# A change to a kernel

A Trainium2 kernel in Tile for eight cores. Each change is traced through the code before it is run; then its result is given, and at the end why.

## The inputs

From the reference program:

~~~python
kernel_name = 'mk_sandwich_d1_jaxref_r4_2019e7'
~~~

The reference program's inputs, by name, type and shape, before any split over the cores:

~~~text
L0_attn_x: bfloat16 [4, 1024, 512]
L0_attn_w_qkv: bfloat16 [1536, 512]
L0_attn_b_qkv: bfloat16 [1536]
L0_attn_w_out: bfloat16 [512, 512]
L0_attn_b_out: bfloat16 [512]
L0_ffn_router_weight: bfloat16 [8, 512]
L0_ffn_gate_up_proj: bfloat16 [8, 704, 512]
L0_ffn_down_proj: bfloat16 [8, 512, 352]
L0_ffn_sh_gate_w: bfloat16 [1408, 512]
L0_ffn_sh_up_w: bfloat16 [1408, 512]
L0_ffn_sh_down_w: bfloat16 [512, 1408]
L0_ffn_shared_gate_w: bfloat16 [1, 512]
~~~

## The kernel

This version passes the check below. Parts that the changes do not touch are left out, as marked.

~~~python
import math
import ml_dtypes
import numpy as np
from concourse import bass, mybir
from concourse.libnrt import PhysicalAddress, get_dma_mask_from_physical, logical_to_physical_core_id
ALL = ("core_a", "core_b", "hbm")
BF = mybir.dt.bfloat16
HF = mybir.dt.float16
F32 = mybir.dt.float32
U32 = mybir.dt.uint32
I32 = mybir.dt.int32
ACT = mybir.ActivationFunctionType
ALU = mybir.AluOpType
AX = mybir.AxisListType
RG = [list(range(8))]
EPS = 1e-5
CAP = 160
NQ = 8 * CAP // 128
NO = 7
EARLY = 7
ROW = 516
FAR = 1 << 20
def input_shard_spec():
    return {
        "L0_attn_x": (("core_a", "core_b"), "hbm", None),
        "L0_ffn_gate_up_proj": (ALL, None, None),
        "L0_ffn_down_proj": (ALL, None, None),
        "L0_ffn_sh_gate_w": (ALL, None),
        "L0_ffn_sh_up_w": (ALL, None),
        "L0_ffn_sh_down_w": (ALL, None),
    }
def _consts():
    n_h = 16
    start = 2.0 ** (-(2.0 ** (-(math.log2(n_h) - 3))))
    slope = np.array([start ** (i + 1) for i in range(n_h)], dtype=np.float64)
    lam = np.exp(-slope)
    pos = np.arange(128, dtype=np.float64)
    diff = pos[None, :] - pos[:, None]
    mask = np.zeros((128, 4, 4, 128))
    qdec = np.zeros((128, 4, 128))
    lamn = np.zeros((128, 4, 4, 32))
    kdec = np.zeros((128, 16))
    for g in range(4):
        for j in range(4):
            h = 4 * g + j
            mask[:, j, g, :] = np.where(diff >= 0, lam[h] ** np.maximum(diff, 0), 0.0)
            qdec[32 * j : 32 * j + 32, g, :] = lam[h] ** (pos + 1.0)
            kdec[:, h] = lam[h] ** (127.0 - pos)
            for n in range(4):
                lamn[32 * j : 32 * j + 32, n, g, :] = lam[h] ** (128.0 * n)
    hf = np.float16
    ident_h = np.eye(128).astype(hf)
    upper = (pos[:, None] < pos[None, :]).astype(hf)
    ones_h = np.ones((128, 128), hf)
    hfc = np.concatenate(
        [ident_h, qdec.reshape(128, 512).astype(hf), upper, ones_h, mask.reshape(128, 2048).astype(hf)], axis=1
    )
    bfc = np.eye(128).astype(ml_dtypes.bfloat16)
    odd = np.zeros((128, 8))
    odd[:, 1::2] = 1.0
    iota8 = np.tile(np.arange(8.0), (128, 1))
    e = np.arange(8)
    tri = np.tile(((e[None, :] < e[:, None]) * 128.0).reshape(1, 64), (128, 1))
    thr = np.tile(CAP + np.arange(4) * 128.0, (128, 1))
    jv = np.tile(np.arange(8.0) * 128.0, (128, 1))
    first = np.tile(np.arange(8.0) * CAP, (128, 1))
    late = np.tile(128.0 * NQ - CAP - CAP * np.arange(8.0), (128, 1))
    fc = np.concatenate([lamn.reshape(128, 512), kdec, odd, iota8, tri, thr, jv, first, late], axis=1).astype(np.float32)
    pair = (np.arange(2)[None, :, None] * 512 + np.arange(4)[None, None, :] * 128 + np.arange(128)[:, None, None])
    pair = pair.reshape(128, 8).astype(np.uint32)
    init = np.zeros((128, ROW // 2), np.uint32)
    init[:, 256] = FAR
    return hfc, bfc, fc, pair, init
def kernel(tc, ins, outs):
    nc = tc.nc
    PE = mybir.EngineType.PE
    out = outs[0]
    x = ins["L0_attn_x"]
    hfc_np, bfc_np, fc_np, pair_np, init_np = _consts()
    hfc_d = nc.inline_tensor(hfc_np, name="hfc")
    bfc_d = nc.inline_tensor(bfc_np, name="bfc")
    fc_d = nc.inline_tensor(fc_np, name="fc")
    pair_d = nc.inline_tensor(pair_np, name="pairc")
    init_d = nc.inline_tensor(init_np, name="initc")
    hS = nc.dram_tensor("hS", [(NQ + NO) * 128, ROW], HF)
    yD = nc.dram_tensor("yD", [1024, 512], BF)
    with (
        tc.sbuf_pool(name="per", bufs=1) as per,
        tc.sbuf_pool(name="wk", bufs=2) as wk,
        tc.psum_pool(name="ps", bufs=4) as ps,
    ):
        att_cm = tc.sbuf_pool(name="att", bufs=1)
        att = att_cm.__enter__()
        pid = nc.vector.partition_id()
        def psum(shape, dt, name):
            return ps.tile(shape, dt, tag="ps", name=name)
        def psum2(shape, dt, name):
            return ps.tile(shape, dt, tag="sc", name=name)
        order = tc.manual_schedule()
        order.__enter__()
        xs = per.tile([128, 4, 512], BF, tag="xs", name="xs")
        xv = x[:, :, :].rearrange("a (t p) h -> p (a t) h", p=128)
        nc.sync.dma_start(out=xs[:, 0:1], in_=xv[:, 0:1])
        nc.scalar.dma_start(out=xs[:, 1:2], in_=xv[:, 1:2])
        nc.sync.dma_start(out=xs[:, 2:4], in_=xv[:, 2:4])
        hfc = per.tile([128, 2944], HF, name="hfc_s")
        nc.scalar.dma_start(out=hfc[:, 0:128], in_=hfc_d[:, 0:128])
        b12 = att.tile([12, 128], BF, name="b12")
        nc.scalar.dma_start(out=b12[:], in_=ins["L0_attn_b_qkv"][:].rearrange("(a b) -> a b", a=12))
        bfc = per.tile([128, 128], BF, name="bfc_s")
        nc.scalar.dma_start(out=bfc[:], in_=bfc_d[:, :])
        wqkv = per.tile([128, 4, 1536], BF, tag="wqkv", name="wqkv")
        for part in (1, 2, 0):
            sl = slice(part * 512, part * 512 + 512)
            nc.sync.dma_start_transpose(out=wqkv[:, :, sl], in_=ins["L0_attn_w_qkv"][sl, :])
        vbias = att.tile([128, 512], BF, name="vbias")
        nc.sync.dma_start(out=vbias[:], in_=ins["L0_attn_b_qkv"][1024:1536].unsqueeze(0).broadcast_to([128, 512]))
        fc = per.tile([128, 512 + 16 + 8 + 8 + 64 + 4 + 8 + 8 + 8], F32, name="fc_s")
        nc.sync.dma_start(out=fc[:], in_=fc_d[:, :])
        m_gu = att.tile([128, 4, 2, 176], BF, name="m_gu")
        nc.sync.dma_start_transpose(out=m_gu[:, :, 0, :], in_=ins["L0_ffn_sh_gate_w"][:, :])
        nc.sync.dma_start_transpose(out=m_gu[:, :, 1, :], in_=ins["L0_ffn_sh_up_w"][:, :])
        m_egu = att.tile([128, 4, 704], BF, name="m_egu")
        nc.sync.dma_start_transpose(out=m_egu[:], in_=ins["L0_ffn_gate_up_proj"][0, :, :])
        nc.sync.dma_start(out=hfc[:, 896:2944], in_=hfc_d[:, 896:2944])
        m_sd = per.tile([128, 11, 64], BF, name="m_sd")
        nc.sync.dma_start_transpose(out=m_sd[:], in_=ins["L0_ffn_sh_down_w"][:, :])
        wout = att.tile([128, 4, 512], BF, name="wout")
        nc.sync.dma_start_transpose(out=wout[:], in_=ins["L0_attn_w_out"][:, :])
        nc.sync.dma_start(out=hfc[:, 128:896], in_=hfc_d[:, 128:896])
        rwn = att.tile([9, 512], BF, name="rwn")
        nc.sync.dma_start(out=rwn[0:8, :], in_=ins["L0_ffn_router_weight"][:, :])
        nc.sync.dma_start(out=rwn[8:9, :], in_=ins["L0_ffn_shared_gate_w"][:, :])
        obias = att.tile([1, 512], BF, name="obias")
        nc.sync.dma_start(out=obias[:], in_=ins["L0_attn_b_out"][:].rearrange("(a b) -> a b", a=1))
        pairt = per.tile([128, 8], U32, name="pairt")
        nc.sync.dma_start(out=pairt[:], in_=pair_d[:, :])
        initt = att.tile([128, ROW // 2], U32, name="initt")
        nc.sync.dma_start(out=initt[:], in_=init_d[:, :])
        ednat = att.tile([128, 4, 352], BF, name="ednat")
        nc.sync.dma_start(
            out=ednat[:], in_=ins["L0_ffn_down_proj"][0, :, :].rearrange("(a p) i -> p a i", p=128)
        )
        nc.sync.dma_start(
            out=hS[:, :].rearrange("(j p) r -> p j r", p=128),
            in_=initt[:].bitcast(HF).unsqueeze(1).broadcast_to([128, NQ + NO, ROW]),
        )
        ident = hfc[:, 0:128]
        qdec = hfc[:, 128:640].rearrange("p (g c) -> p g c", g=4)
        upper = hfc[:, 640:768]
        ones_h = hfc[:, 768:896]
        mask = hfc[:, 896:2944].rearrange("p (a b) -> p a b", a=4)
        lamn = fc[:, 0:512]
        kdec = fc[:, 512:528]
        oddt = fc[:, 528:536]
        iota8 = fc[:, 536:544]
        tri = fc[:, 544:608].rearrange("p (a b) -> p a b", a=8)
        thr = fc[:, 608:612]
        jv = fc[:, 612:620]
        first = fc[:, 620:628]
        late = fc[:, 628:636]
        neghalf = per.tile([128, 4], F32, name="neghalf")
        nc.gpsimd.memset(neghalf[:], -0.5)
        ones = per.tile([1, 128], BF, name="ones")
        nc.gpsimd.memset(ones[:], 1.0)
        bd = att.tile([128, 4, 4, 128], HF, name="bd")
        nc.gpsimd.memset(bd[:], 0.0)
        sloc = att.tile([128, 5, 128], F32, name="sloc")
        nc.gpsimd.memset(sloc[:, 0, :], 0.0)
# ... lines 170 to 173 left out
        a_gu = per.tile([128, 8, 8, 176], BF, name="a_gu")
        a_egu = per.tile([128, 8, 4, 704], BF, name="a_egu")
        a_ed = per.tile([128, 8, 3, 512], BF, name="a_ed")
        a_st = per.tile([128, 8, 128], HF, name="a_st")
        m_st = per.tile([128, 128], HF, name="m_st")
        def rstd_of(var, rstd, k):
            ve = wk.tile([128, k], F32, tag=f"ve{k}", name="ve")
            nc.vector.tensor_scalar_add(ve[:], var, EPS)
            nc.gpsimd.tensor_tensor(out=rstd, in0=ve[:], in1=neghalf[:, 0:k], op=ALU.pow)
        def stats(src, mv):
            st = wk.tile([128, 6], F32, tag="st", name="st", bufs=4)
            nc.vector.bn_stats(out=st[:], in_=src)
            nc.vector.bn_aggr(out=mv, in_=st[:])
        u = per.tile([128, 4, 512], HF, name="u")
        sh2 = per.tile([128, 4], F32, name="sh2")
        hT = per.tile([128, 4, 512], HF, name="hT")
        rw_s = per.tile([128, 4, 16], BF, name="rw_s")
        gate = per.tile([128, 4], F32, name="gate")
        posu = per.tile([128, 2, 4], U32, name="posu")
        ej = per.tile([1, 16], I32, name="ej")
        if True:
            zk = att.tile([128, 2 * 4 * ROW], HF, tag="zk", name="zk")
            zT = zk[:, 0:2048].rearrange("p (a b) -> p a b", a=4)
            kd = zk[:, 2048:4096].rearrange("p (a b) -> p a b", a=4)
            mv1 = att.tile([128, 4, 2], F32, name="mv1")
            rs1 = att.tile([128, 4], F32, name="rs1")
            zs = []
            def znorm(t):
                z = wk.tile([128, 512], HF, tag="z", name="z", bufs=4)
                nc.vector.tensor_scalar(
                    out=z[:], in0=xs[:, t, :], scalar1=mv1[:, t, 0:1], scalar2=rs1[:, t : t + 1],
                    op0=ALU.subtract, op1=ALU.mult,
                )
                zs.append(z)
# ... lines 208 to 224 left out
            def bcast(k, dst, src, pattern, cc=cc, sems=sems):
                inc = cc.remote_dma_broadcast_einops(dst, src, remote_sem=sems[k], repeat=pattern)
                cc.wait_inc(sems[k], inc, acquire=[dst])
            bt = psum2([128, 12], BF, "bt")
            nc.tensor.transpose(bt[:], b12[:], bfc[0:12, 0:12])
            bcol = att.tile([128, 12], F32, name="bcol")
            nc.scalar.copy(bcol[:], bt[:])
            def ztrans(t):
                tp = psum([128, 4, 128], HF, "tp")
                for hc in range(4):
                    nc.tensor.transpose(tp[:, hc, :], zs[t][:, hc * 128 : hc * 128 + 128], ident)
                if t < 3:
                    nc.scalar.copy(zT[:, :, t * 128 : t * 128 + 128], tp[:])
                else:
                    nc.vector.tensor_copy(zT[:, :, t * 128 : t * 128 + 128], tp[:])
            qT = att.tile([128, 4, 512], HF, name="qT")
            qdT = att.tile([128, 4, 512], HF, name="qdT")
            kT = att.tile([128, 4, 512], HF, name="kT")
            vv = att.tile([128, 4, 512], HF, name="vv")
            def kproj(g, half):
                ts = slice(half * 256, half * 256 + 256)
                pk = psum2([128, 256], F32, "pk")
                for hc in range(4):
                    nc.tensor.matmul(
                        pk[:], wqkv[:, hc, 512 + g * 128 : 640 + g * 128], zT[:, hc, ts], start=hc == 0, stop=hc == 3
                    )
                nc.scalar.activation(kT[:, g, ts], pk[:], ACT.Identity, bias=bcol[:, 4 + g : 5 + g])
# ... lines 252 to 261 left out
            def vproj(t):
                pv = psum([128, 512], F32, "pv")
                for hc in range(4):
                    nc.tensor.matmul(
                        pv[:], zT[:, hc, t * 128 : t * 128 + 128], wqkv[:, hc, 1024:1536], start=hc == 0, stop=hc == 3
                    )
                nc.vector.tensor_tensor(out=vv[:, t, :], in0=pv[:], in1=vbias[:], op=ALU.add)
            def kdecay(n):
                tk = psum2([128, 16, 32], HF, "tk")
                for g in range(4):
                    nc.tensor.transpose(
                        tk[:, 4 * g : 4 * g + 4, :].rearrange("p a b -> p (a b)"), kT[:, g, n * 128 : n * 128 + 128], ident
                    )
                nc.vector.tensor_tensor(
                    out=kd[:, n, :].rearrange("p (h d) -> p h d", h=16),
                    in0=tk[:],
                    in1=kdec.unsqueeze(2).broadcast_to([128, 16, 32]),
                    op=ALU.mult,
                )
            def qproj(g, half):
                ts = slice(half * 256, half * 256 + 256)
                pq = psum([128, 256], F32, "pq")
                for hc in range(4):
                    nc.tensor.matmul(
                        pq[:], wqkv[:, hc, g * 128 : g * 128 + 128], zT[:, hc, ts], start=hc == 0, stop=hc == 3
                    )
                nc.scalar.activation(qT[:, g, ts], pq[:], ACT.Identity, bias=bcol[:, g : g + 1])
            def qdecay(half):
                ts = slice(half * 256, half * 256 + 256)
                for g in range(4):
                    nc.vector.tensor_tensor(
                        out=qdT[:, g, ts].rearrange("p (n c) -> p n c", n=2),
                        in0=qT[:, g, ts].rearrange("p (n c) -> p n c", n=2),
                        in1=qdec[:, g : g + 1, :].broadcast_to([128, 2, 128]),
                        op=ALU.mult,
                    )
            par = att.tile([128, 1], F32, name="par")
            nc.vector.tensor_copy(par[:], oddt[:, bass.ds(pid, 1)])
            lamp = att.tile([128, 512], HF, name="lamp")
            nc.vector.tensor_scalar_mul(lamp[:], lamn, par[:])
            tmps = {}
            def uproj(n):
                up = psum([128, 4, 32], F32, "up")
                for h in range(16):
                    hs = slice(h * 32, h * 32 + 32)
                    j = h % 4
                    nc.tensor.matmul(up[32 * j : 32 * j + 32, h // 4, :], kd[:, n, hs], vv[:, n, hs], start=True, stop=True)
                upv = up[:].rearrange("p g d -> p (g d)")
                if n:
                    nc.vector.tensor_add(sloc[:, n + 1, :] if n < 3 else m_st[:], tmps[n][:], upv)
                else:
                    nc.vector.tensor_copy(sloc[:, 1, :], upv)
            def decay(n):
                tmps[n] = wk.tile([128, 128], F32, tag="stmp", name="stmp")
                nc.vector.tensor_mul(tmps[n][:], sloc[:, n, :], lamn[:, 128:256])
# ... lines 317 to 329 left out
            mvo = att.tile([128, 4, 2], F32, name="mvo")
            r2 = att.tile([128, 4], F32, name="r2")
            r3 = att.tile([128, 4], F32, name="r3")
            raws = {}
            sTms, oaccs, aTs, pos_ = {}, {}, {}, {}
            def fill(bank, k):
                for _ in range(k):
                    nc.tensor.matmul(bank, wout[:, 0, 0:128], wout[:, 0, :], start=True, stop=True, skip_group_check=True)
            def mask_mul(n, j):
                eng = nc.gpsimd if n == 2 and j == 2 or n == 1 and j == 3 else nc.vector
                src = raws[n, j][:] if (n, j) in raws else scs[n][j][:].rearrange("p g c -> p (g c)")
                eng.tensor_tensor(out=sTms[n][:, j, :], in0=src, in1=mask[:, j, :], op=ALU.mult)
            def raw_copy(n, j):
                raw = raws[n, j] = att.tile([128, 512], HF, tag="raw", name="raw", bufs=8)
                nc.scalar.copy(raw[:], scs[n][j][:].rearrange("p g c -> p (g c)"))
            scs = {}
            def scores(n, direct=False, copies=True):
                cs = slice(n * 128, n * 128 + 128)
                if n < 2:
                    sTm = sTms[n] = att.tile([128, 4, 512], HF, name=f"sTm{n}")
                else:
                    if n == 2:
                        sTms["late"] = per.tile([128, 2, 4, 512], HF, tag="wqkv", name="sTm_late")
                    sTm = sTms[n] = sTms["late"][:, n - 2]
                sc = scs[n] = [psum2([128, 4, 128], F32, f"sc{j}") for j in range(4)]
                for j in range(4):
# ... lines 356 to 358 left out
                for j in range(4 if copies else 0):
                    src = sc[j][:].rearrange("p g c -> p (g c)")
                    if direct and j == 0:
                        nc.vector.tensor_tensor(out=sTm[:, j, :], in0=src, in1=mask[:, j, :], op=ALU.mult)
                    else:
                        raw_copy(n, j)
                        mask_mul(n, j)
            def intra_bank(n, k):
                oaccs[n] = psum([128, 4, 128], F32, "oacc")
                fill(oaccs[n][:].rearrange("p g c -> p (g c)"), k)
# ... lines 369 to 382 left out
            def states():
                carry = att.tile([128, 4, 128], HF, name="carry")
                nc.vector.tensor_tensor(
                    out=carry[:], in0=a_st[:, bass.ds(pid & 6, 1), :].broadcast_to([128, 4, 128]),
                    in1=lamp[:].rearrange("p (n f) -> p n f", n=4), op=ALU.mult,
                )
                tot = att.tile([128, 4, 128], HF, name="tot")
# ... lines 390 to 395 left out
            def inter(n):
                cs = slice(n * 128, n * 128 + 128)
                for g in range(4):
                    nc.tensor.matmul(
                        oaccs[n][:, g, :], bd[:, n, g, :], qdT[:, g, cs], start=False, stop=g == 3, skip_group_check=True
                    )
            def inter_copy(n):
                aT = aTs[n] = att.tile([128, 4, 128], HF, tag="aT", name="aT", bufs=2)
                nc.scalar.copy(aT[:], oaccs[n][:])
            sto = {}
            def po_bank(t, k):
                po = pos_[t] = psum([128, 512], F32, "po") if t < 2 else psum2([128, 512], F32, "po")
                fill(po[:], k)
            def proj(t, k=0):
                if t not in pos_:
                    po_bank(t, k)
                po = pos_[t]
                nc.tensor.matmul(po[:], ones[:], obias[:], start=True, stop=False)
                for g in range(4):
                    nc.tensor.matmul(po[:], aTs[t][:, g, :], wout[:, g, :], start=False, stop=g == 3)
            def rsqrt(dst, var):
                rstd_of(var, dst, 1)
            def bs_o(t):
                sto[t] = wk.tile([128, 6], F32, tag="st", name="st", bufs=4)
                nc.vector.bn_stats(out=sto[t][:], in_=pos_[t][:])
            def ag_o(t):
                nc.vector.bn_aggr(out=mvo[:, t, :], in_=sto[t][:])
                rsqrt(r2[:, t : t + 1], mvo[:, t, 1:2])
            su = att.tile([128, 4], F32, name="su")
            ssu = att.tile([128, 4], F32, name="ssu")
            mu = att.tile([128, 4], F32, name="mu")
            m2 = att.tile([128, 4], F32, name="m2")
            def mk_u(t):
                nc.vector.scalar_tensor_tensor(
                    out=u[:, t, :], in0=pos_[t][:], scalar=r2[:, t : t + 1], in1=xs[:, t, :],
                    op0=ALU.mult, op1=ALU.add, accum_out=su[:, t : t + 1],
                )
                sq = wk.tile([128, 512], HF, tag="z", name="sq", bufs=4)
                nc.scalar.activation(
                    sq[:], u[:, t, :], ACT.Square, scale=512.0 ** -0.5, accum_out=ssu[:, t : t + 1]
                )
            def mean_u(t):
                c = slice(t, t + 1)
                nc.vector.tensor_scalar_mul(mu[:, c], su[:, c], 1.0 / 512)
                nc.vector.tensor_scalar(
                    out=m2[:, c], in0=mu[:, c], scalar1=mu[:, c], scalar2=EPS, op0=ALU.mult, op1=ALU.subtract
                )
            def var_u(t):
                c = slice(t, t + 1)
                nc.vector.tensor_sub(m2[:, c], ssu[:, c], m2[:, c])
                nc.gpsimd.tensor_tensor(out=r3[:, c], in0=m2[:, c], in1=neghalf[:, c], op=ALU.pow)
            def norm(t):
                nc.vector.tensor_scalar(
                    out=hrow[:, 0, t, 0:512], in0=u[:, t, :], scalar1=mu[:, t : t + 1], scalar2=r3[:, t : t + 1],
                    op0=ALU.subtract, op1=ALU.mult,
                )
            def htrans(t, both=False):
                tp2 = psum([128, 4, 128], HF, "tp2")
                for hc in range(4):
                    nc.tensor.transpose(tp2[:, hc, :], hrow[:, 0, t, hc * 128 : hc * 128 + 128], ident)
                m = 2 if both else 4
                nc.scalar.copy(hT[:, 0:m, t * 128 : t * 128 + 128], tp2[:, 0:m])
                if both:
                    nc.vector.tensor_copy(hT[:, m:4, t * 128 : t * 128 + 128], tp2[:, m:4])
            def fill_ps(k):
                fill(psum([128, 512], F32, "idle")[:], k)
# ... lines 462 to 464 left out
            def gu_mm(half, b, mid=None, bank=psum2):
                if not acts:
                    acts.append(per.tile([128, 11, 512], BF, tag="wqkv", name="act"))
# ... lines 468 to 478 left out
            def gu_post(half, b):
                ts = slice(half * 256, half * 256 + 256)
                pg, pu = gus[half, b]
                sg = gu_silu(half, b)
                nc.vector.tensor_mul(acts[0][:, b, ts], pu[:], sg[:])
            def gu_silu(half, b):
                if (half, b) not in sgs:
                    if not half or b < EARLY:
                        sg = wk.tile([128, 256], BF, tag="sg", name="sg", bufs=2)
                    else:
                        sg = ffn.tile([128, 256], BF, tag="sg", name="sg", bufs=4)
                    sgs[half, b] = sg
                    nc.scalar.activation(sg[:], gus[half, b][0][:], ACT.Silu)
                return sgs[half, b]
            def gu_evac(half, b):
                pg, pu = gus[half, b]
                sg = gus[half, b] = att.tile([128, 2, 256], BF, tag="raw", name="sgu", bufs=8)
                nc.scalar.activation(sg[:, 0], pg[:], ACT.Silu)
                nc.scalar.copy(sg[:, 1], pu[:])
            def gu_mul(half, b):
                ts = slice(half * 256, half * 256 + 256)
                sg = gus[half, b]
                nc.vector.tensor_mul(acts[0][:, b, ts], sg[:, 0], sg[:, 1])
            def shared_gu(half, lo, hi):
                for b in range(lo, hi):
                    gu_mm(half, b)
                    gu_post(half, b)
            m_eds = []
            def own_down(b):
                if not b:
                    m_eds.append(per.tile([128, 3, 512], BF, tag="xs", name="m_ed"))
                m_ed = m_eds[0]
                lo = (0, 128, 224)[b]
                td = psum([128, 4, 128], BF, "td")
                for a in range(4):
                    nc.tensor.transpose(td[:, a, :], ednat[:, a, lo : lo + 128], bfc[:])
                nc.scalar.copy(m_ed[:, b, :], td[:].rearrange("p a b -> p (a b)"))
                if b == 2:
                    nc.vector.memset(m_ed[0:32, 2, :], 0.0)
            def router_w():
                rT = psum([128, 4, 16], BF, "rT")
                for hc in range(4):
                    nc.tensor.transpose(rT[:, hc, 0:9], rwn[:, hc * 128 : hc * 128 + 128], bfc[0:9, 0:9])
                nc.scalar.copy(rw_s[:, :, 0:9], rT[:, :, 0:9])
            hrow_t = att.tile([128, 2 * 4 * ROW], HF, tag="zk", name="hrow")
# ... lines 524 to 585 left out
            ag_o(2)
            htrans(1)
            proj(3, 1)
            mk_u(2)
            mean_u(2)
            bs_o(3)
            ag_o(3)
            var_u(2)
            gu_mm(0, 0)
            gu_evac(0, 0)
            mk_u(3)
            mean_u(3)
            norm(2)
            gu_mm(0, 1)
            gu_evac(0, 1)
            gu_mm(0, 2)
            htrans(2)
            var_u(3)
            gu_evac(0, 2)
            lg = psum([128, 4, 16], F32, "lg")
            ls = att.tile([128, 4, 16], F32, name="ls")
            mx = att.tile([128, 4, 8], F32, name="mx")
            mi = att.tile([128, 4, 8], U32, name="mi")
            def logits(lo, hi):
                for t in range(lo, hi):
                    for hc in range(4):
                        nc.tensor.matmul(
                            lg[:, t, 0:9], hT[:, hc, t * 128 : t * 128 + 128], rw_s[:, hc, 0:9],
                            start=hc == 0, stop=hc == 3,
                        )
            def picks(lo, hi):
                nc.vector.tensor_copy(ls[:, lo:hi, 0:8], lg[:, lo:hi, 0:8])
                for t in range(lo, hi):
                    nc.vector.max(out=mx[:, t, :], in_=ls[:, t, 0:8])
                for t in range(lo, hi):
                    nc.vector.max_index(out=mi[:, t, :], in_max=mx[:, t, :], in_values=ls[:, t, 0:8])
            oh = att.tile([128, 2, 4, 8], F32, name="oh")
            ms = att.tile([128, 4, 8], HF, name="ms")
            rkf = att.tile([128, 4, 8], F32, name="rkf")
            base2 = att.tile([128, 8], F32, name="base2")
            cmp_ = att.tile([128, 8, 4], F32, name="cmp_")
            ntl = att.tile([128, 8], F32, name="ntl")
            cs_ = att.tile([128, 8, 9], F32, name="cs_")
            nc.gpsimd.tensor_copy(cs_[:, :, 8:9], late.unsqueeze(2))
            base = att.tile([128, 8], F32, name="base")
            slot = att.tile([128, 4, 8], F32, name="slot")
            prod = att.tile([128, 2, 4, 8], F32, name="prod")
            def bc48(v):
                return v.unsqueeze(1).broadcast_to([128, 4, 8])
            norm(3)
            htrans(3)
            logits(0, 3)
            picks(0, 3)
            gu_mm(0, 3, lambda: logits(3, 4))
            for t in range(4):
                nc.gpsimd.tensor_copy(hrow[:, 1, t, 0:512], hrow[:, 0, t, 0:512])
            picks(3, 4)
            dm = att.tile([128, 4], F32, name="dm")
            th = att.tile([128, 4], F32, name="th")
            nc.vector.tensor_sub(dm[:], mx[:, :, 0], mx[:, :, 1])
            nc.scalar.activation(th[:], dm[:], ACT.Tanh, scale=0.5)
            gth = att.tile([128, 4], F32, name="gth")
            nc.scalar.activation(gth[:], lg[:, :, 8], ACT.Tanh, scale=0.5)
            nc.vector.tensor_tensor(
                out=oh[:],
                in0=iota8.unsqueeze(1).unsqueeze(1).broadcast_to([128, 2, 4, 8]),
                in1=mi[:, :, 0:2].rearrange("p t k -> p k t").unsqueeze(3).broadcast_to([128, 2, 4, 8]),
                op=ALU.is_equal,
            )
            nc.vector.tensor_add(ms[:], oh[:, 0], oh[:, 1])
            rk = psum([128, 8, 8], F32, "rk")
            rkv = rk[:].rearrange("p a b -> p (a b)")
            msv = ms[:].rearrange("p a b -> p (a b)")
            tt = psum([128, 8], F32, "tt")
            def ranks():
                for t in range(4):
                    nc.tensor.matmul(tt[:], ones_h, ms[:, t, :], start=t == 0, stop=t == 3)
                nc.tensor.matmul(rkv[:, 0:32], upper, msv, start=True, stop=False, skip_group_check=True)
                for q in range(1, 4):
                    nc.tensor.matmul(
                        rkv[:, 8 * q : 32], ones_h, msv[:, 0 : 32 - 8 * q], start=False, stop=q == 3, skip_group_check=True
                    )
            for k, half in enumerate((0.5, -0.5)):
                nc.vector.tensor_scalar(
                    out=hrow[:, k, :, 514:516], in0=th[:].unsqueeze(2).broadcast_to([128, 4, 2]), scalar1=half, scalar2=0.5,
                    op0=ALU.mult, op1=ALU.add,
                )
            gu_mm(0, 4, ranks)
            gu_evac(0, 3)
            for b in range(4, 6):
                gu_evac(0, b)
                if b < 5:
                    gu_mm(0, b + 1)
            nc.vector.tensor_tensor(
                out=cmp_[:], in0=tt[:].unsqueeze(2).broadcast_to([128, 8, 4]),
                in1=thr.unsqueeze(1).broadcast_to([128, 8, 4]), op=ALU.is_gt,
            )
            nc.vector.tensor_reduce(out=ntl[:], in_=cmp_[:], axis=AX.X, op=ALU.add)
            nc.vector.tensor_tensor(out=rkf[:], in0=rk[:, 0:4, :], in1=bc48(first), op=ALU.add)
            nc.vector.tensor_tensor(out=cs_[:, :, 0:8], in0=tri, in1=ntl[:].unsqueeze(1).broadcast_to([128, 8, 8]), op=ALU.mult)
            nc.vector.tensor_reduce(out=base2[:], in_=cs_[:], axis=AX.X, op=ALU.add)
            nc.vector.scalar_tensor_tensor(
                out=slot[:], in0=rk[:, 0:4, :], scalar=CAP - 0.5, in1=bc48(base2[:]), op0=ALU.is_gt, op1=ALU.mult
            )
            nc.vector.tensor_add(slot[:], slot[:], rkf[:])
            nc.vector.tensor_tensor(
                out=prod[:].rearrange("p k t e -> p k (t e)"),
                in0=oh[:].rearrange("p k t e -> p k (t e)"),
                in1=slot[:].rearrange("p t e -> p (t e)").unsqueeze(1).broadcast_to([128, 2, 32]),
                op=ALU.mult,
            )
            with nc.allow_low_precision(reason="one integer and seven zeros"):
                nc.vector.tensor_reduce(
                    out=posu[:].rearrange("p k t -> p (k t)"), in_=prod[:].rearrange("p k t e -> p (k t) e"),
                    axis=AX.X, op=ALU.add,
                )
            scat = []
            for t in range(4):
                for k in range(2):
                    i = nc.gpsimd.indirect_dma_start(
                        out=hS[:, :],
                        out_offset=bass.IndirectOffsetOnAxis(ap=posu[:, k, t : t + 1], axis=0),
                        in_=hrow[:, k, t, :],
                        in_offset=None,
                    )
                    for p in scat:
                        tc.declare_no_dep(i.ins, p.ins, reason="slots are unique")
                    scat.append(i)
            ende = att.tile([1, 8], F32, name="ende")
            ecmp = att.tile([1, 8, 8], F32, name="ecmp")
            ejf = att.tile([1, 16], F32, name="ejf")
            v = nc.vector
            small = [
                lambda: v.scalar_tensor_tensor(
                    out=sh2[:], in0=mvo[:, :, 0], scalar=-1.0, in1=r2[:], op0=ALU.mult, op1=ALU.mult
                ),
                lambda: v.tensor_scalar(out=gate[:], in0=gth[:], scalar1=0.5, scalar2=0.5, op0=ALU.mult, op1=ALU.add),
                lambda: v.tensor_sub(base[0:1], base2[0:1], late[0:1]),
                lambda: v.scalar_tensor_tensor(
                    out=ende[:], in0=ntl[0:1], scalar=128.0, in1=base[0:1], op0=ALU.mult, op1=ALU.add
                ),
                lambda: v.tensor_reduce(out=ejf[:, 8:9], in_=ntl[0:1], axis=AX.X, op=ALU.add),
                lambda: v.tensor_tensor(
                    out=ecmp[:], in0=ende[:].unsqueeze(1).broadcast_to([1, 8, 8]),
                    in1=jv[0:1].unsqueeze(2).broadcast_to([1, 8, 8]), op=ALU.is_le,
                ),
                lambda: v.tensor_reduce(out=ejf[:, 0:8], in_=ecmp[:], axis=AX.X, op=ALU.add),
                lambda: v.tensor_scalar_min(ejf[:, 0:8], ejf[:, 0:8], 7.0),
                lambda: v.tensor_copy(ej[:, 0:9], ejf[:, 0:9]),
            ]
            for b in range(6, 11):
                gu_mm(0, b)
                gu_evac(0, b)
                gu_mul(0, 2 * b - 12)
                gu_mul(0, 2 * b - 11)
                if 7 <= b < 10:
                    own_down(b - 7)
            for b in range(EARLY):
                gu_mm(1, b)
                if not b:
                    gu_mul(0, 10)
                gu_post(1, b)
                for f in small[2 * b : 2 * b + 2] if b < EARLY - 1 else small[2 * b :]:
                    f()
            order.__exit__(None, None, None)
        cc_cm.__exit__(None, None, None)
        att_cm.__exit__(None, None, None)
        ffn_cm = tc.sbuf_pool(name="ffn", bufs=1, reuse_waits="tile")
        ffn = ffn_cm.__enter__()
        a_sd = ffn.tile([128, 11, 8, 64], BF, name="a_sd")
        if True:
            act = acts[0]
            XT = ffn.tile([128, 4, NQ * 128], HF, name="XT")
            ids = ffn.tile([128, NQ, 4], HF, name="ids")
            wts = ffn.tile([128, NQ, 1], F32, name="wts")
            tick = ffn.tile([1, 4], HF, name="tick")
            parts = (0, 160, 640, 1280)
            slots = hS[0 : NQ * 128, 512:516].rearrange("(s q c) r -> q c s r", s=2, q=4)
            for q in range(3):
                lo, hi = parts[q : q + 2]
                nc.sync.dma_start_transpose(out=XT[:, :, lo:hi], in_=hS[lo:hi, 0:512])
            nc.sync.dma_start(
                out=ids[:, 0:8, :], in_=hS[0 : NQ * 128, 512:516].rearrange("(e c) r -> c e r", e=8)[0:128]
            )
            for q in range(4):
                nc.sync.dma_start(out=ids[32 * q : 32 * q + 32, 8:10, :], in_=slots[q, 128:160])
            _, (nlate,) = nc.values_load_multi_w_load_instructions(
                ej[0:1, 8:9], min_val=0, max_val=NO,
                skip_runtime_bounds_check_because="8 experts with at most 512 of 1024 pairs",
            )
            def segments(j):
                if j < 8:
                    return [(0, 128, j, 0)]
                return [(32 * q, 32, 4 * (j - 8) + q, 128) for q in range(4)]
            def expert_act(eg, eu):
                es = ffn.tile([128, 352], BF, tag="esl", name="es")
                nc.scalar.activation(es[:], eg[:], ACT.Silu)
                at = ffn.tile([128, 352], BF, tag="atl", name="at")
                nc.vector.tensor_mul(at[:], eu[:], es[:])
                return at
            aT2s = {}
            def gate_up(e):
                eg = psum2([128, 3, CAP], F32, "eg")
                eu = psum2([128, 3, CAP], F32, "eu")
                for dst, off in ((eg, 0), (eu, 352)):
                    for b, lo in enumerate((0, 128, 224)):
                        for hc in range(4):
                            nc.tensor.matmul(
                                dst[:, b, :], a_egu[:, e, hc, off + lo : off + lo + 128],
                                XT[:, hc, e * CAP : (e + 1) * CAP], start=hc == 0, stop=hc == 3,
                            )
                es = ffn.tile([128, 3, CAP], BF, tag="es", name="es", bufs=3)
                nc.scalar.activation(es[:], eg[:], ACT.Silu)
                aT2s[e] = ffn.tile([128, 3, CAP], BF, tag="aT2", name="aT2", bufs=8)
                nc.vector.tensor_mul(aT2s[e][:], eu[:], es[:])
            def at_transposed(at):
                ap_ = psum([128, 3, 128], BF, "ap_")
                for b, lo in enumerate((0, 128, 224)):
                    nc.tensor.transpose(ap_[:, b, :], at[:, lo : lo + 128], bfc[:])
                aT2 = ffn.tile([128, 3, 128], BF, tag="aT2l", name="aT2")
                nc.vector.tensor_copy(aT2[:], ap_[:])
                return aT2
            yscat = []
            Y = ffn.tile([128, 2, 4, 512], BF, name="Y")
            yv = yD[:, :].rearrange("(k t p) h -> p k t h", k=2, p=128)
            def store_y(py, id_col, wt, late="", bufs=6):
                ys = ffn.tile([128, 512], BF, tag="ys" + late, name="ys", bufs=bufs)
                nc.scalar.activation(ys[:], py[:], ACT.Identity, scale=wt)
                return nc.gpsimd.indirect_dma_start(
                    out=yD[:, :],
                    out_offset=bass.IndirectOffsetOnAxis(ap=id_col.bitcast(U32), axis=0),
                    in_=ys[:],
                    in_offset=None,
                    bounds_check=1023,
                    oob_is_err=False,
                )
            def down(j):
                py = psum([128, 512], F32, "py")
                for b in range(3):
                    for p0, m, e, c0 in segments(j):
                        nc.tensor.matmul(
                            py[p0 : p0 + m, :], aT2s[e][:, b, c0 : c0 + m], a_ed[:, e, b, :],
                            start=b == 0, stop=b == 2, skip_group_check=True,
                        )
                i = store_y(py, ids[:, j, 0:2], wts[:, j])
                for p in yscat:
                    tc.declare_no_dep(i.ins, p.ins, reason="pair rows are unique, and none of chunk 0 past the whole tiles")
                yscat.append(i)
            def late_tile(k):
                rows = slice((NQ + k) * 128, (NQ + k) * 128 + 128)
                _, (e,) = nc.values_load_multi_w_load_instructions(
                    ej[0:1, k : k + 1], engines=[PE], min_val=0, max_val=7,
                    skip_runtime_bounds_check_because="ej counts experts and is clamped to 7",
                )
                xr = ffn.tile([128, 512], HF, tag="xr", name="xr")
                nc.sync.dma_start(out=xr[:], in_=hS[rows, 0:512])
                idk = ffn.tile([128, 4], HF, tag="idk", name="idk")
                nc.sync.dma_start(out=idk[:], in_=hS[rows, 512:516])
                wk1 = ffn.tile([128, 1], F32, tag="wk1", name="wk1")
                nc.vector.tensor_copy(wk1[:], idk[:, 2:3])
                xp = psum([128, 4, 128], HF, "xp")
                for hc in range(4):
                    nc.tensor.transpose(xp[:, hc, :], xr[:, hc * 128 : hc * 128 + 128], ident)
                xt = ffn.tile([128, 4, 128], HF, tag="xt", name="xt")
                nc.vector.tensor_copy(xt[:], xp[:])
                eg = psum([128, 352], F32, "eg")
                eu = psum([128, 352], F32, "eu")
                for dst, lo in ((eg, 0), (eu, 352)):
                    for hc in range(4):
                        nc.tensor.matmul(
                            dst[:], xt[:, hc, :], a_egu[:, bass.ds(e, 1), hc, lo : lo + 352], start=hc == 0, stop=hc == 3
                        )
                aT2 = at_transposed(expert_act(eg, eu))
                py = psum([128, 512], F32, "py")
                for b in range(3):
                    nc.tensor.matmul(py[:], aT2[:, b, :], a_ed[:, bass.ds(e, 1), b, :], start=b == 0, stop=b == 2)
                store_y(py, idk[:, 0:2], wk1[:], "l", 1)
            pfs = {}
            def shared_down(t, lo=0, hi=11):
                if lo == 0:
                    pfs[t] = psum2([128, 512], F32, "pf")
                for b in range(lo, hi):
                    nc.tensor.matmul(
                        pfs[t][:], act[:, b, t * 128 : t * 128 + 128], a_sd[:, b].rearrange("p r k -> p (r k)"),
                        start=b == 0, stop=b == 10,
                    )
            def load_y():
                for t in range(1, 4):
                    nc.sync.dma_start(out=Y[:, :, t, :], in_=yv[:, :, t, :])
            def pair_sum(t):
                nc.vector.tensor_add(Y[:, 0, t], Y[:, 0, t], Y[:, 1, t])
            vs = {}
            def combine(t):
                vs[t] = ffn.tile([128, 512], F32, tag="v", name="v", bufs=2)
                nc.vector.scalar_tensor_tensor(
                    out=vs[t][:], in0=pfs[t][:], scalar=gate[:, t : t + 1], in1=Y[:, 0, t], op0=ALU.mult, op1=ALU.add
                )
            tail = tc.manual_schedule(engines={PE, mybir.EngineType.Activation, mybir.EngineType.DVE})
            tail.__enter__()
            if True:
                gate_up(0)
                for q in range(3):
                    nc.gpsimd.tensor_copy(tick[:, q : q + 1], XT[0:1, 0, parts[q] : parts[q] + 1])
                cc2 = tc.collective(replica_groups=RG, shared_outs=[a_ed[:], a_sd[:], tick[:]], sems=2)
                cc = cc2.__enter__()
                bcast(1, a_ed[:], m_eds[0][:], "R p a k -> S p R a k", cc, cc.sems)
                bcast(0, a_sd[:], m_sd[:], "R p a k -> S p a R k", cc, cc.sems)
                cc2.__exit__(None, None, None)
                for j in range(1, 8):
                    gate_up(j)
                    if 3 <= j < 7:
                        nc.scalar.activation(u[:, j - 3, :], u[:, j - 3, :], ACT.Identity, bias=sh2[:, j - 3 : j - 2])
                nc.vector.tensor_copy(wts[:], ids[:, :, 2:3])
                for j in range(NQ):
                    down(j)
                    if j == 7:
                        i = nc.sync.dma_start(out=Y[:, :, 0, :], in_=yv[:, :, 0, :])
                        yscat.append(i)
                load_y()
                shared_down(0)
                shared_down(1, 0, 2)
            with tc.If(nlate > 0):
                for k in range(NO):
                    if k == 0:
                        late_tile(0)
                    else:
                        with tc.If(nlate > k):
                            late_tile(k)
                load_y()
        a_out = a_egu[:].rearrange("p a b c -> p (a b c)")[:, 0:16384].rearrange("p (t r h) -> p t r h", t=4, r=8)
        with tc.collective(replica_groups=RG, shared_outs=[a_out], sems=9) as cc:
            sems = cc.sems
            ov = out[:, :, :].rearrange("b (s t p) h -> t p (b s) h", s=2, p=128)
            mv4 = ffn.tile([128, 4, 2], F32, name="mv4")
            r4 = ffn.tile([128, 4], F32, name="r4")
            sty = {}
            def bs_y(t):
                sty[t] = wk.tile([128, 6], F32, tag="st", name="st", bufs=4)
                nc.vector.bn_stats(out=sty[t][:], in_=vs[t][:])
            def ag_y(t):
                nc.vector.bn_aggr(out=mv4[:, t, :], in_=sty[t][:])
                rstd_of(mv4[:, t, 1:2], r4[:, t : t + 1], 1)
            nm4 = ffn.tile([128, 4], F32, name="nm4")
            fny = {}
            def norm_y(t):
                fns = fny[t] = [ffn.tile([128, 256], HF, tag=f"fn{part}", name="fn", bufs=2) for part in range(2)]
                nc.vector.scalar_tensor_tensor(
                    out=nm4[:, t : t + 1], in0=mv4[:, t, 0:1], scalar=-1.0, in1=r4[:, t : t + 1], op0=ALU.mult, op1=ALU.mult
                )
                for part in range(2):
                    cs = slice(part * 256, (part + 1) * 256)
                    nc.scalar.activation(
                        fns[part][:], vs[t][:, cs], ACT.Identity, bias=nm4[:, t : t + 1], scale=r4[:, t : t + 1]
                    )
            def emit(t, between=None):
                for part in range(2):
                    cs = slice(part * 256, part * 256 + 256)
                    if part and between:
                        between()
                    nc.vector.tensor_add(a_out[:, t, 0, cs], fny[t][part][:], u[:, t, cs])
                    for arm in tc.SwitchCoreId([mybir.EngineType.Pool, mybir.EngineType.SP]):
                        rank = arm.logical % 8
                        chip = [
                            logical_to_physical_core_id(arm.logical - rank + r, arm.node_id_4, trn_type="TRN2")
                            for r in range(8)
                        ]
                        if rank:
                            pa = PhysicalAddress.from_phys(chip[0], node_id=arm.node_id_4)
                            send = cc.remote_dma(
                                a_out[:, t, rank, cs], a_out[:, t, 0, cs], remote_sem=sems[2 * t + part], pid=pa.pnc,
                                routing_id=pa.rid, dma_engine_mask=get_dma_mask_from_physical(chip[rank], chip[0]),
                                local_sem=sems[8],
                            )
                            for p in [egu_sent.ins, *cc.barrier_signals]:
                                tc.declare_no_dep(send.ins, p, reason="the sum that is sent has waited for it")
                            if t == 3 and part == 1:
                                n = get_dma_mask_from_physical(chip[rank], chip[0]).bit_count()
                                cc.wait_inc(sems[8], 8 * n, acquire_for_writing=[a_out[:, :, 0]], block_collective=True)
                        else:
                            if t == 0 and part == 0:
                                cc.wait_entry_barrier(synchronizes=[a_out[:, :, 1:8]])
                            inc = sum(get_dma_mask_from_physical(c, chip[0]).bit_count() for c in chip[1:])
                            cc.wait_inc(sems[2 * t + part], inc, acquire=[a_out[:, t, 1:8, cs]])
                            nc.sync.dma_start(out=ov[t, :, :, cs], in_=a_out[:, t, :, cs])
            if True:
                def late_mm(i):
                    if EARLY + i < 11:
                        gu_mm(1, EARLY + i, bank=psum)
                        gu_silu(1, EARLY + i)
                def late_post(i):
                    if EARLY + i < 11:
                        gu_post(1, EARLY + i)
                shared_down(1, 2)
                late_mm(0)
                pair_sum(0)
                combine(0)
                bs_y(0)
                ag_y(0)
                late_mm(1)
                late_post(0)
                late_post(1)
                pair_sum(1)
                shared_down(2, 0, EARLY)
                norm_y(0)
                combine(1)
                emit(0, lambda: bs_y(1))
                late_mm(2)
                late_mm(3)
                ag_y(1)
                late_post(2)
                pair_sum(2)
                late_post(3)
                norm_y(1)
                shared_down(2, EARLY)
                emit(1, lambda: combine(2))
                bs_y(2)
                ag_y(2)
                pair_sum(3)
                norm_y(2)
                shared_down(3)
                combine(3)
                emit(2, lambda: bs_y(3))
                ag_y(3)
                norm_y(3)
                emit(3)
        tail.__exit__(None, None, None)
        ffn_cm.__exit__(None, None, None)
~~~

## The check

Each version is built for the chip and then run in the instruction-level simulator with its race detector on. The run must end, and the outputs must be finite and agree with the reference within bounds. A version can fail by a data race, a semaphore race, a deadlock, NaN or inf, wrong values, a read of memory that it has not written, or a refusal by the build. The simulator fills memory that was never written with NaN and refuses most reads of bytes that still belong to an earlier tile. Tile gives a tile its slot at its first write; tiles of one tag take their slots in the order in which the code first writes them, while other ready work may be reordered; a deadlock over slots is found when the kernel is built.

## Change 1, to the kernel above

~~~diff
--- before.py
+++ after.py
@@ -15,6 +15,7 @@
 RG = [list(range(8))]
 EPS = 1e-5
 CAP = 160
+LIM = 132
 NQ = 8 * CAP // 128
 NO = 7
 EARLY = 7
@@ -61,10 +62,10 @@
     iota8 = np.tile(np.arange(8.0), (128, 1))
     e = np.arange(8)
     tri = np.tile(((e[None, :] < e[:, None]) * 128.0).reshape(1, 64), (128, 1))
-    thr = np.tile(CAP + np.arange(4) * 128.0, (128, 1))
+    thr = np.tile(LIM + np.arange(4) * 128.0, (128, 1))
     jv = np.tile(np.arange(8.0) * 128.0, (128, 1))
     first = np.tile(np.arange(8.0) * CAP, (128, 1))
-    late = np.tile(128.0 * NQ - CAP - CAP * np.arange(8.0), (128, 1))
+    late = np.tile(128.0 * NQ - LIM - CAP * np.arange(8.0), (128, 1))
     fc = np.concatenate([lamn.reshape(128, 512), kdec, odd, iota8, tri, thr, jv, first, late], axis=1).astype(np.float32)
     pair = (np.arange(2)[None, :, None] * 512 + np.arange(4)[None, None, :] * 128 + np.arange(128)[:, None, None])
     pair = pair.reshape(128, 8).astype(np.uint32)
@@ -685,7 +686,7 @@
             nc.vector.tensor_tensor(out=cs_[:, :, 0:8], in0=tri, in1=ntl[:].unsqueeze(1).broadcast_to([128, 8, 8]), op=ALU.mult)
             nc.vector.tensor_reduce(out=base2[:], in_=cs_[:], axis=AX.X, op=ALU.add)
             nc.vector.scalar_tensor_tensor(
-                out=slot[:], in0=rk[:, 0:4, :], scalar=CAP - 0.5, in1=bc48(base2[:]), op0=ALU.is_gt, op1=ALU.mult
+                out=slot[:], in0=rk[:, 0:4, :], scalar=LIM - 0.5, in1=bc48(base2[:]), op0=ALU.is_gt, op1=ALU.mult
             )
             nc.vector.tensor_add(slot[:], slot[:], rkf[:])
             nc.vector.tensor_tensor(
@@ -901,7 +902,6 @@
                     if j == 7:
                         i = nc.sync.dma_start(out=Y[:, :, 0, :], in_=yv[:, :, 0, :])
                         yscat.append(i)
-                load_y()
                 shared_down(0)
                 shared_down(1, 0, 2)
             with tc.If(nlate > 0):
@@ -911,7 +911,7 @@
                     else:
                         with tc.If(nlate > k):
                             late_tile(k)
-                load_y()
+            load_y()
         a_out = a_egu[:].rearrange("p a b c -> p (a b c)")[:, 0:16384].rearrange("p (t r h) -> p t r h", t=4, r=8)
         with tc.collective(replica_groups=RG, shared_outs=[a_out], sems=9) as cc:
             sems = cc.sems
@@ -984,9 +984,9 @@
                 late_mm(1)
                 late_post(0)
                 late_post(1)
+                norm_y(0)
                 pair_sum(1)
                 shared_down(2, 0, EARLY)
-                norm_y(0)
                 combine(1)
                 emit(0, lambda: bs_y(1))
                 late_mm(2)
@@ -994,8 +994,8 @@
                 ag_y(1)
                 late_post(2)
                 pair_sum(2)
+                norm_y(1)
                 late_post(3)
-                norm_y(1)
                 shared_down(2, EARLY)
                 emit(1, lambda: combine(2))
                 bs_y(2)
~~~

### Trace

1. The diff, hunk by hunk.
 - `LIM = 132` is a new constant; `CAP` stays 160.
 - `thr` and `late`, columns of `fc`, use `LIM`; shapes stay [128,4] and [128,8].
 - The `slot` comparison scalar becomes `LIM - 0.5`.
 - `load_y()` leaves the place before `shared_down(0)`.
 - `load_y()` leaves the `tc.If(nlate > 0)` body and stands after it, unconditional; it touches `Y` tiles 1 to 3 and `yD`.
 - `norm_y(0)` moves ahead of `pair_sum(1)` and `shared_down(2, 0, EARLY)`; it touches `nm4`, `fn0`, `fn1`.
 - `norm_y(1)` moves ahead of `late_post(3)`, with the same buffers.

2. Slot arithmetic. For rank r of expert e, r ≤ 131 gives slot `160e + r`. For r ≥ 132, `base2` adds 128·(late tiles of lower experts) + 1280 − 132 − 160e, so the slot is 1280 + 128·prev + (r − 132). For e=0, r=132 this is 1280, the first late row; for e=7, r=131 it is 1251, inside 1280. All three uses of the limit changed together. `base` is `base2 - late`, so `late` cancels and `ende` still holds 128 times the running tile count. Slots are unique and contiguous per late tile.

3. Does `NO = 7` still suffice? The thresholds are 132, 260, 388 and 516. An expert has at most 512 pairs, hence at most 3 late tiles. An expert with n late tiles needs at least 132 + 128(n−1) + 1 = 128n + 5 pairs. Eight tiles need more than 1024 pairs, but only 1024 exist. The total is at most 7, and the last row is 1280 + 896 − 1 = 2175, inside `hS` with 17·128 = 2176 rows. `max_val=NO` also holds.

4. Who writes rows 132 to 159 of each expert? No scatter reaches them now. `initt` fills every `hS` row with zeros and `init[:, 256] = FAR`, so features and weight are 0 and the index is 1048576. `gate_up` reads zeros there, and `bounds_check=1023` with `oob_is_err=False` drops those stores. Chunks 8 and 9 still take columns 128 to 159, of which 128 to 131 may be real. No NaN enters there.

5. The load of `Y[:, :, 0, :]` at j == 7 is declared independent of the scatters of chunks 8 and 9. Can a pair of token tile 0 now fall outside chunks 0 to 7? Its rank counts only earlier tokens of tile 0, so it is at most 127. Since 127 < 132, it never goes late and sits in the first 128 columns. The exemption remains true.

6. Late tiles run for experts holding 133 to 160 pairs, which formerly stayed early. `late_tile(0)` reads `hS[1280:1408]`, takes e from `ej`, transposes, and forms gate and up over 352 columns. `at_transposed` cuts at 0, 128 and 224, and `own_down` zeroes the first 32 rows of chunk 2, so the overlap counts once. The weight comes from `idk[:, 2:3]`, index bits from `idk[:, 0:2]`. `eg` is 352·4 = 1408 bytes, within one 2 KiB bank. The result is the same expert function.

7. Does the moved `load_y` read before the late scatters? It follows the `If` in code and reads `yD`, which `store_y` writes with no exemption for late stores. The Trainium skill says a DMA's data has landed only at the full semaphore count; Tile generates that wait from the `yD` access. Chunk stores are also earlier writers of `yD`, and the exemptions in `yscat` join only those stores and the tile-0 load. When `nlate` is 0, all 1024 rows come from `down`; otherwise the late stores supply the rest. The removed early load takes away only a read that might have met unwritten rows. `pair_sum(1)` comes after this load, and `pair_sum(0)` uses the load at j == 7.

8. Does `norm_y(0)` run before its inputs or block a queue? `combine(0)`, `bs_y(0)` and `ag_y(0)` precede it; `r4` comes from the GpSimd power, whose input DVE has already produced. Its ACT work follows `late_mm(1)`'s Silu. The moved operations need nothing from `pair_sum(1)` or `shared_down(2)`.

9. `norm_y(1)` follows `ag_y(1)`. Its `fn` tiles take the second of two slots; `norm_y(2)` reuses the first after `emit(0)`. `vs[2]` reuses the slot of `vs[0]`, whose last reader is now earlier. `late_post(3)` needs `sg` and `pu` from `late_mm(3)`, already issued, and `norm_y(1)` does not wait on it. No cycle forms.

10. No fault is established. `gu_mm` is partly left out, but its calls keep their order. The riskiest new access is the unconditional `yD` read, ordered after the late stores by `load_y()` following the `If` without any `declare_no_dep`. The remaining doubt is the late branch being taken more often. The forecast is that the version passes.

Verdict before the run: it passes the check (chance of passing: 83 in 100).

### Result

The version passed the check.

## Why change 1 passed

A near version produced NaN or inf:

~~~text
concourse.bass_interp.WorkerFailure: Worker process crashed during simulation: 1 (exit code 1), 2 (exit code 1), 3 (exit code 1), 4 (exit code 1), 5 (exit code 1), 6 (exit code 1), 7 (exit code 1), 8 (exit code 1)
Worker 1 raised bass_rust.NonfiniteError: yD has 12288 nan elements, 9.375%
(The other workers' errors are in this exception's `raised`, and on stderr.)
~~~

From that version to this one:

~~~diff
--- before.py
+++ after.py
@@ -903,5 +903,4 @@
                         i = nc.sync.dma_start(out=Y[:, :, 0, :], in_=yv[:, :, 0, :])
                         yscat.append(i)
-                load_y()
                 shared_down(0)
                 shared_down(1, 0, 2)
@@ -913,5 +912,5 @@
                         with tc.If(nlate > k):
                             late_tile(k)
-                load_y()
+            load_y()
         a_out = a_egu[:].rearrange("p a b c -> p (a b c)")[:, 0:16384].rearrange("p (t r h) -> p t r h", t=4, r=8)
         with tc.collective(replica_groups=RG, shared_outs=[a_out], sems=9) as cc:
~~~

The easiest place to break was the read of `yD` by `load_y()`. With `LIM = 132`, a pair of rank 132 or more goes to a late row, and only `late_tile` stores its row of `yD`. In the passing version the single `load_y()` stands after the whole `tc.If(nlate > 0)`, with no `declare_no_dep` on it. Tile therefore orders it behind the `store_y` calls of both branches of work.

The near version called `load_y()` before `shared_down(0)` as well, and again inside the `If`. Its message, "yD has 12288 nan elements, 9.375%", fits that first call: 12288 / 512 is 24 rows, and 12288 / 0.09375 is 131072 = 128·2·512, the size of one `yv[:, :, t, :]` load. Likely these are 24 pairs still waiting for `late_tile`. The second load would have overwritten them, but the simulator fills unwritten memory with NaN and stops at the read.

The rule comes from the check and the message. The kernel before the change has the same early load. There the limit 160 protected it: likely no expert exceeded it, so `down` wrote all 1024 rows.

Tile 0 is loaded at `j == 7` and stays safe: its ranks reach at most 127, below 132.

On a chip. No chip run of this version is shown, and a pass in the simulator leaves that open.

The trace in hindsight. The forecast was right. Step 7 decided it: the unconditional `load_y()` follows the late stores, and the early load it replaces "might have met unwritten rows". Step 5 closed the matching risk for token tile 0. The recounts of steps 2 to 4 hold: slots 1280 and 1251, last row 2175 of 2176, at most 7 late tiles. The near version's 24 unwritten rows also settle step 10's doubt about the late branch: the inputs do send pairs there at limit 132, so the passing run exercised it. Step 10 notes that `gu_mm` is partly left out, and nothing in the verdict depends on it.

To carry over. When a change lowers a capacity limit so that an overflow branch starts to run, check every read of the result buffer that is issued before that branch, even one that the branch later repeats.
